# A change to a kernel

A Trainium2 kernel in Tile for eight cores. Each change is traced through the code before it is run; then its result is given, and at the end why.

## The inputs

From the reference program:

~~~python
kernel_name = 'mk_macaron_d1_jaxref_r4_2dcbd9'
~~~

The reference program's inputs, by name, type and shape, before any split over the cores:

~~~text
L0_attn_x: bfloat16 [8, 512, 512]
L0_attn_Wq: bfloat16 [512, 1024]
L0_attn_Wk: bfloat16 [512, 256]
L0_attn_Wv: bfloat16 [512, 128]
L0_attn_Wo: bfloat16 [512, 512]
L0_attn_lq1: bfloat16 [16, 32]
L0_attn_lq2: bfloat16 [16, 32]
L0_attn_lk1: bfloat16 [16, 32]
L0_attn_lk2: bfloat16 [16, 32]
L0_attn_rms_w: bfloat16 [32]
L0_ffn_router_w: bfloat16 [512, 16]
L0_ffn_router_b: bfloat16 [16]
L0_ffn_expert_w: bfloat16 [512, 512]
L0_ffn_expert_b: bfloat16 [512]
~~~

## The kernel

This version passes the check below. Parts that the changes do not touch are left out, as marked.

~~~python
import contextlib
import numpy as np
import ml_dtypes
import concourse.tile as tile
import concourse.bass as bass
from concourse import mybir
from concourse.libnrt import PhysicalAddress, get_dma_mask_from_physical, logical_to_physical_core_id
F32 = mybir.dt.float32
F16 = mybir.dt.float16
BF16 = mybir.dt.bfloat16
I32 = mybir.dt.int32
ALU = mybir.AluOpType
ACTF = mybir.ActivationFunctionType
AX = mybir.AxisListType
B, S, E, H, KVH, D = 8, 512, 512, 16, 4, 32
NE = 16
LAM_INIT = 0.8 - 0.6 * float(np.exp(-0.3 * 0))
NEG = -1e30
RG = [list(range(8))]
def input_shard_spec():
    return {"L0_attn_x": (("core_a", "core_b", "hbm"), None, None)}
def _consts():
# ... lines 23 to 68 left out
def kernel(tc, ins, outs):
# ... lines 70 to 80 left out
    with contextlib.ExitStack() as es:
        P1 = es.enter_context(tc.sbuf_pool(name="persist", bufs=1))
        W = es.enter_context(tc.sbuf_pool(name="work", bufs=2))
        W4 = es.enter_context(tc.sbuf_pool(name="work4", bufs=4))
        PE_ = es.enter_context(tc.psum_pool(name="pse", bufs=4))
        PD = es.enter_context(tc.psum_pool(name="psd", bufs=2))
        PM = es.enter_context(tc.psum_pool(name="psm", bufs=1))
        x_sb = P1.tile([128, 4, 512], BF16, name="x_sb")
        cb = P1.tile([128, cb_np.shape[1]], BF16, name="cb")
# ... lines 90 to 92 left out
        rw = P1.tile([128, 4, 16], BF16, name="rw")
        nc.scalar.dma_start(out=rw[:], in_=ins["L0_ffn_router_w"].rearrange("(c p) n -> p c n", p=128))
        rb = P1.tile([1, 16], BF16, name="rb")
        nc.scalar.dma_start(out=rb[:], in_=ins["L0_ffn_router_b"].rearrange("(o n) -> o n", o=1))
        warm = P1.tile([1, 2], F32, name="warm")
# ... lines 98 to 100 left out
        cf = P1.tile([128, cf_np.shape[1]], F32, name="cf")
        nc.sync.dma_start(out=cf[:], in_=cf_d[:])
        Wq = P1.tile([128, 4, 1024], BF16, name="Wq")
        for h in range(2):
            nc.sync.dma_start(out=Wq[:, :, 512 * h:512 * h + 512], in_=ins["L0_attn_Wq"][:, 512 * h:512 * h + 512].rearrange("(c p) n -> p c n", p=128))
        Wkv = P1.tile([128, 4, 400], BF16, name="Wkv")
# ... lines 107 to 109 left out
        rope = P1.tile([128, 4, 2, 64], F16, name="rope")
        nc.sync.dma_start(out=rope[:], in_=rope_d[:].rearrange("p (t s n) -> p t s n", t=4, s=2))
        We_t = P1.tile([128, 2048], BF16, name="We", tag="We")
        We = We_t[:, 0:2048].rearrange("p (c n) -> p c n", c=4)
        nc.sync.dma_start(out=We, in_=ins["L0_ffn_expert_w"].rearrange("(c p) n -> p c n", p=128))
        be = P1.tile([1, 512], BF16, name="be")
        nc.sync.dma_start(out=be[:], in_=ins["L0_ffn_expert_b"].rearrange("(o n) -> o n", o=1))
        cs = P1.tile([16, 388], F32, name="cs")
        nc.sync.dma_start(out=cs[:], in_=cs_d[:])
        ci = P1.tile([128, 8], I32, name="ci")
        nc.sync.dma_start(out=ci[:], in_=ci_d[:])
        c16 = P1.tile([128, 144], F16, name="c16")
        nc.sync.dma_start(out=c16[:], in_=c16_d[:])
        nc.sync.dma_start(out=cb[:, 256:], in_=cb_d[:, 256:])
        lq = P1.tile([16, 4, 32], BF16, name="lq")
        for i, nm in enumerate(["lq1", "lk1", "lq2", "lk2"]):
            nc.sync.dma_start(out=lq[:, i, :], in_=ins["L0_attn_" + nm][:, :])
        Wo = P1.tile([128, 4, 512], BF16, name="Wo")
        rmsw = P1.tile([128, 1], BF16, name="rmsw")
# ... lines 129 to 137 left out
        onecol = cf[:, 306:307]
# ... lines 139 to 149 left out
        def weight_prep():
            csr_ps = PM.tile([128, 16], F32, name="csr_ps", tag="mm")
            for c in range(4):
                nc.tensor.matmul(csr_ps[:], ones, rw[:, c, :], start=(c == 0), stop=(c == 3))
            rb_ps = PM.tile([128, 16], F32, name="rb_ps", tag="mm")
            nc.tensor.matmul(rb_ps[:], ones[0:1, :], rb[:], start=True, stop=True)
            csr = P1.tile([128, 16], F32, name="csr")
            nc.vector.tensor_scalar(out=csr[:], in0=csr_ps[:], scalar1=-1.0, scalar2=None, op0=ALU.mult)
            rbb = P1.tile([128, 16], F32, name="rbb")
            nc.vector.tensor_copy(rbb[:], rb_ps[:])
            state["csr"], state["rbb"] = csr, rbb
        def attn_prep():
            vt = P1.tile([128, 4, 4, 33], BF16, name="vt")
            nc.gpsimd.memset(vt[:], 1.0)
            kz = P1.tile([128, 4, 2, 512], F16, name="kz")
            nc.gpsimd.memset(kz[:], 0.0)
            state.update(kz=kz, vt=vt)
        def lambda_steps():
            rmsws = P1.tile([128, 1], F32, name="rmsws")
            nc.gpsimd.tensor_scalar(out=rmsws[:], in0=rmsw[:], scalar1=float(1.0 - LAM_INIT), scalar2=None, op0=ALU.mult)
            lp = W.tile([16, 2, 32], F32, name="lp")
# ... lines 171 to 173 left out
            ls = W.tile([16, 2], F32, name="ls")
            nc.vector.tensor_reduce(out=ls[:], in_=lp[:], axis=AX.X, op=ALU.add)
            le = W.tile([16, 2], F32, name="le")
            nc.scalar.activation(le[:], ls[:], ACTF.Exp)
            yield
            lamh = W.tile([16, 1], F32, name="lamh")
            nc.vector.scalar_tensor_tensor(out=lamh[:], in0=le[:, 0:1], scalar=LAM_INIT, in1=le[:, 1:2], op0=ALU.add, op1=ALU.subtract)
            lamr = W.tile([16, 4], F32, name="lamr")
            nc.vector.tensor_scalar(out=lamr[:], in0=lamoh[0:16, :], scalar1=lamh[:], scalar2=None, op0=ALU.mult)
            yield
            lam_ps = PD.tile([128, 4], F32, name="lam_ps", tag="dT")
            nc.tensor.matmul(lam_ps[:], lamsel[0:16, :], lamr[:], start=True, stop=True)
            lam = P1.tile([128, 4], F32, name="lam")
            nc.vector.tensor_copy(lam[:], lam_ps[:])
            lamc = P1.tile([128, 4, 2], F32, name="lamc")
# ... lines 189 to 191 left out
        def stats(tag):
            st = P1.tile([128, 4, 6], F32, name="st" + tag)
            state["st" + tag] = st
            mv = P1.tile([128, 4, 2], F32, name="mv" + tag)
            ve = P1.tile([128, 4], F32, name="ve" + tag)
            rstd = P1.tile([128, 4], F32, name="rstd" + tag)
            def f(t, src):
                nc.vector.bn_stats(st[:, t, :], src)
                nc.vector.bn_aggr(mv[:, t, :], st[:, t, :])
                nc.gpsimd.tensor_scalar(out=ve[:, t:t + 1], in0=mv[:, t, 1:2], scalar1=1e-5, scalar2=None, op0=ALU.add)
                nc.gpsimd.tensor_tensor(out=rstd[:, t:t + 1], in0=ve[:, t:t + 1], in1=mhalf[:, 0:1], op=ALU.pow)
            return f, mv, rstd
        def transpose_tile(sb, dst, t, eng):
            tp = PM.tile([128, 4, 128], BF16, name="tp", tag="mm")
            for c in range(4):
                nc.tensor.transpose(tp[:, c, :], sb[:, c * 128:(c + 1) * 128], ident)
            if eng is nc.scalar:
                eng.copy(dst[:, :, t * 128:(t + 1) * 128], tp[:])
            else:
                eng.tensor_copy(dst[:, :, t * 128:(t + 1) * 128], tp[:])
        class FFN:
            def __init__(self, tag):
                self.tag = tag
                self.sf, self.mv, self.rstd = stats(tag)
                self.st = state["st" + tag]
                self.Sx = P1.tile([128, 4, 16], F32, name="Sx" + tag)
                self.ST = P1.tile([16, 512], F32, name="ST" + tag, tag="ST")
            def pre_steps(self, t, l0):
                l1 = W.tile([128, 16], F32, name="l1")
                nc.vector.scalar_tensor_tensor(out=l1[:], in0=state["csr"][:], scalar=self.mv[:, t, 0:1], in1=l0, op0=ALU.mult, op1=ALU.add)
                yield
                l2 = W.tile([128, 16], F32, name="l2")
                nc.vector.scalar_tensor_tensor(out=l2[:], in0=l1[:], scalar=self.rstd[:, t:t + 1], in1=state["rbb"][:], op0=ALU.mult, op1=ALU.add)
                mx = W.tile([128, 1], F32, name="lmx")
                nc.vector.tensor_reduce(out=mx[:], in_=l2[:], axis=AX.X, op=ALU.max, negate=True)
                ex = W.tile([128, 16], F32, name="lexp")
                sm = W.tile([128, 1], F32, name="lsm")
                nc.scalar.activation(ex[:], l2[:], ACTF.Exp, bias=mx[:], scale=1.0, accum_out=sm[:])
                yield
                rs = W.tile([128, 1], F32, name="lrs")
                nc.vector.reciprocal(rs[:], sm[:])
                nc.vector.tensor_scalar(out=self.Sx[:, t, :], in0=ex[:], scalar1=rs[:], scalar2=None, op0=ALU.mult)
                stp = atb[0:16, 384:512]
                nc.tensor.transpose(stp, self.Sx[:, t, :], identf)
                yield
                nc.vector.tensor_copy(self.ST[:, t * 128:(t + 1) * 128], stp)
            def normed(self, t):
                nc.gpsimd.tensor_scalar(out=self.xn[:, t, :], in0=self.x[:, t, :], scalar1=self.mv[:, t, 0:1], scalar2=self.rstd[:, t:t + 1], op0=ALU.subtract, op1=ALU.mult)
            def turned(self, t):
                tr(self.xn[:, t, :], self.xT, t)
            def expert(self, t):
                u = PE_.tile([128, 512], F32, name="u", tag="en")
                for c in range(4):
                    nc.tensor.matmul(u[:], self.xT[:, c, t * 128:(t + 1) * 128], We[:, c, :], start=(c == 0), stop=False)
                nc.tensor.matmul(u[:], ones[0:1, :], be[:], start=False, stop=True)
                nc.scalar.mul(self.y[:, t, :], u[:], 0.5)
            def exchange(self):
                self.recv = P1.tile([16, 512], F32, name="recv" + self.tag, tag="recv")
                with tc.collective(replica_groups=RG, shared_outs=[self.recv[:]], sems=1) as cc:
                    (sem,) = cc.sems
                    inc = cc.remote_dma_broadcast_einops(self.recv[:], self.ST[:], remote_sem=sem, rearrange="R (S e) t -> S (R e) t")
                    cc.wait_inc(sem, inc, acquire=[self.recv[:]])
            def select(self, fill=lambda where: None):
                tag, recv = self.tag, self.recv
                vps = [PE_.tile([128, 512], F32, name="vps%d" % i, tag="en")[:] for i in range(2)]
                for r2 in range(2):
                    nc.tensor.matmul(vps[r2], selr[0:16, r2 * 128:(r2 + 1) * 128], recv[:], start=True, stop=True)
                vals_t = P1.tile([128, 1024], F32, name="vals" + tag, tag="vals")
# ... lines 260 to 263 left out
                NR = 6
                lo_i = P1.tile([128, NR + 1], I32, name="lo_i" + tag)
                thr_i = P1.tile([128, NR], I32, name="thr_i" + tag)
                bs_i = P1.tile([128, NR], I32, name="bs_i" + tag)
                nc.vector.memset(lo_i[:, 0:1], 0)
                for r in range(NR):
                    s = 26 - 4 * r
                    th = ci[:, 0:1] if r == 0 else thr_i[:, r:r + 1]
                    junk = P1.tile([128, 1024], BF16, name="junk", tag="dgx")
                    cnt = W.tile([128, 1], F16, name="cnt")
                    nc.vector.tensor_scalar(out=junk[:], in0=vals, scalar1=th.bitcast(F32), scalar2=0.0,
                                            op0=ALU.is_ge, op1=ALU.add, accum_out=cnt[:])
                    tot = PM.tile([128, 16], F32, name="tot", tag="mm")
# ... lines 277 to 282 left out
                    j2 = W.tile([128, 16], F32, name="j2")
                    idx = W.tile([128, 1], F32, name="idx")
# ... lines 285 to 292 left out
                tsel = W.tile([128, 2], F32, name="tsel")
                nc.vector.tensor_scalar(out=tsel[:], in0=ohe, scalar1=lo_i[:, NR:NR + 1].bitcast(F32), scalar2=None, op0=ALU.mult)
                tps = PM.tile([128, 2], F32, name="tps", tag="mm")
                nc.tensor.matmul(tps[:], pick, tsel[:], start=True, stop=True)
                tmine = P1.tile([128, 2], F32, name="tmine" + tag)
                nc.vector.tensor_copy(tmine[:], tps[:])
                tall = P1.tile([128, 8, 2], F32, name="tall" + tag)
# ... lines 300 to 304 left out
                ge = W.tile([128, 4, 16], F32, name="ge")
# ... lines 306 to 308 left out
                self.w = P1.tile([128, 4], F32, name="w" + tag)
                nc.vector.tensor_reduce(out=self.w[:], in_=ge[:], axis=AX.X, op=ALU.add)
        ET = mybir.EngineType
# ... lines 312 to 315 left out
        xrT = P1.tile([128, 4, 512], BF16, name="xrT", tag="xrT")
        lg = PM.tile([128, 4, 16], F32, name="lg1", tag="at")
        vxe = P1.tile([128, 4], F32, name="vxe")
        stdx = P1.tile([128, 4], F32, name="stdx")
        seq = [0, 1, 2, 3]
        for t in seq:
            nc.vector.bn_stats(st[:, t, :], x_sb[:, t, :])
            nc.vector.bn_aggr(mv[:, t, :], st[:, t, :])
            tp = PE_.tile([128, 4, 128], BF16, name="tpx", tag="en")
# ... lines 325 to 334 left out
        def keep_warm(n):
            wps = PD.tile([128, 512], F32, name="wps", tag="dT")
            for i in range(n):
                nc.tensor.matmul(wps[:], ident, x_sb[:, i % 4, :], start=True, stop=True)
        keep_warm(7)
        def b16(ap):
            return ap.unsqueeze(2).broadcast_to([128, 4, 16])
        xn = P1.tile([128, 4, 512], BF16, name="xn1", tag="x1a")
        def norm(eng, t):
            eng.tensor_scalar(out=xn[:, t, :], in0=x_sb[:, t, :], scalar1=mv[:, t, 0:1], scalar2=rstd[:, t:t + 1], op0=ALU.subtract, op1=ALU.mult)
        l1 = W.tile([128, 4, 16], F32, name="l1a")
# ... lines 346 to 349 left out
        mx = W.tile([128, 4], F32, name="mx4")
# ... lines 351 to 353 left out
        lgr = P1.tile([128, 4, 16], F32, name="lgr")
        nc.scalar.copy(lgr[:], lg[:])
        norm(nc.vector, 0)
        sm = W.tile([128, 4], F32, name="sm4")
        nc.vector.tensor_reduce(out=sm[:], in_=f1.Sx[:], axis=AX.X, op=ALU.add)
        nc.vector.reciprocal(sm[:], sm[:])
        nc.vector.tensor_tensor(out=f1.Sx[:], in0=f1.Sx[:], in1=b16(sm[:]), op=ALU.mult)
        stp = PM.tile([16, 4, 128], F32, name="stp1", tag="mm")
# ... lines 362 to 367 left out
        xnT = P1.tile([128, 4, 512], BF16, name="xnT", tag="xnT")
        ycT = P1.tile([128, 4, 512], BF16, name="ycT", tag="xrT")
        AB = P1.tile([128, 2, 4, 1408], F16, name="AB", tag="AB")
        y1 = P1.tile([128, 4, 512], F32, name="y1", tag="y")
        cov = P1.tile([128, 4], F32, name="cov")
        yr = P1.tile([128, 4, 16], F32, name="yr")
        sy = P1.tile([128, 2, 4], F32, name="sy")
        my = P1.tile([128, 4], F32, name="my")
        def tr(src, dst, t):
            tp = PD.tile([128, 4, 128], BF16, name="tpf", tag="dT")
            for c in range(4):
                nc.tensor.transpose(tp[:, c, :], src[:, c * 128:(c + 1) * 128], ident)
            nc.scalar.copy(dst[:, :, t * 128:(t + 1) * 128], tp[:])
        for t in range(1, 4):
            norm(nc.vector, t)
        for t in range(4):
            tr(xn[:, t, :], xnT, t)
        keep_warm(3)
        nc.gpsimd.tensor_tensor(out=stdx[:], in0=vxe[:], in1=rstd[:], op=ALU.mult)
        attn_prep()
        Rs, Ts, ycs = {}, {}, {}
        def proj(part, t, ci):
            T = ycT if part else xnT
            if ci == 0:
                Rs[part, t] = W.tile([128, 20, 64], F16, name="R", bufs=3)
            R = Rs[part, t]
            ps = PE_.tile([128, 512], F32, name="pj", tag="en")
            wn = 400 if ci == 2 else 512
            for c in range(4):
                wt = Wkv[:, c, 0:wn] if ci == 2 else Wq[:, c, 512 * ci:512 * ci + 512]
                nc.tensor.matmul(ps[:, 0:wn], T[:, c, t * 128:(t + 1) * 128], wt, start=(c == 0), stop=(c == 3))
            if ci < 2:
                nc.scalar.copy(R[:, 8 * ci:8 * ci + 8, :].rearrange("p h (a w i) -> p (h a) w i", a=2, w=2),
                               ps[:].rearrange("p (m i w) -> p m w i", i=16, w=2))
            else:
                nc.scalar.mul(R[:, 16:20, :].rearrange("p h (a w i) -> p (h a) w i", a=2, w=2),
                              ps[:, 0:256].rearrange("p (m i w) -> p m w i", i=16, w=2), float(1.0 / np.sqrt(D)))
                nc.scalar.copy(AB[:, part, t, 1280:1408], ps[:, 256:384])
                if part:
                    nc.scalar.copy(yr[:, t, :], ps[:, 384:400])
        def half(ap, w):
            return ap.rearrange("p h (a w i) -> p h a w i", a=2, w=2)[:, :, :, w, :]
        def q4(ap, a):
            return ap[:, 0:16, :].rearrange("p (g h) (a e) -> p a g h e", g=4, a=2)[:, a]
        def k4(ap):
            return ap[:, 16:20, :].rearrange("p g (a e) -> p g a e", a=2)
        def rope1(part, t):
            T1 = W.tile([128, 20, 64], F16, name="T1", bufs=3)
            T2 = W.tile([128, 20, 64], F16, name="T2", bufs=3)
            Ts[part, t] = T1, T2
            nc.vector.tensor_tensor(out=T1[:], in0=Rs[part, t][:], in1=rope[:, t, 0, :].unsqueeze(1).broadcast_to([128, 20, 64]), op=ALU.mult)
        def rope2(part, t):
            R = Rs.pop((part, t))
            T1, T2 = Ts.pop((part, t))
            sin = rope[:, t, 1, :].rearrange("p (a w i) -> p a w i", a=2, w=2)
            for w in range(2):
                nc.vector.tensor_tensor(out=half(T2[:], w), in0=half(R[:], 1 - w), in1=sin[:, :, w, :].unsqueeze(1).broadcast_to([128, 20, 2, 16]), op=ALU.mult)
            eng = nc.vector if (part, t) == (1, 3) else nc.gpsimd
            for a in range(2):
                eng.tensor_tensor(out=AB[:, part, t, 0:1024].rearrange("p (a h g e) -> p a g h e", a=2, h=4, g=4)[:, a], in0=q4(T1[:], a), in1=q4(T2[:], a), op=ALU.add)
            eng.tensor_tensor(out=AB[:, part, t, 1024:1280].rearrange("p (a g e) -> p g a e", a=2, g=4), in0=k4(T1[:]), in1=k4(T2[:]), op=ALU.add)
        def expert1(t):
            u = PD.tile([128, 512], F32, name="u1", tag="dT")
            for c in range(4):
                nc.tensor.matmul(u[:], xnT[:, c, t * 128:(t + 1) * 128], We[:, c, :], start=(c == 0), stop=False)
            nc.tensor.matmul(u[:], ones[0:1, :], be[:], start=False, stop=True)
            nc.scalar.activation(y1[:, t, :], u[:], ACTF.Copy, scale=0.5, accum_out=sy[:, 0, t:t + 1])
            sqj = W.tile([128, 512], BF16, name="sqj")
            nc.scalar.activation(sqj[:], u[:], ACTF.Square, scale=0.5, accum_out=sy[:, 1, t:t + 1])
        def centre(t):
            nc.vector.tensor_scalar(out=my[:, t:t + 1], in0=sy[:, 0, t:t + 1], scalar1=1.0 / 512, scalar2=None, op0=ALU.mult)
            ycs[t] = W.tile([128, 512], BF16, name="yc", bufs=4)
            nc.vector.tensor_scalar(out=ycs[t][:], in0=y1[:, t, :], scalar1=my[:, t:t + 1], scalar2=None, op0=ALU.subtract)
        def covar(t):
            cvj = W.tile([128, 512], BF16, name="cvj", tag="sqj")
            nc.vector.tensor_tensor_reduce(out=cvj[:], in0=xn[:, t, :], in1=ycs[t][:], scale=1.0, scalar=0.0, op0=ALU.mult, op1=ALU.add, accum_out=cov[:, t:t + 1])
        eeb = P1.tile([128, 16384], BF16, name="eeb", tag="big")
        ees = P1.tile([128, 8192], BF16, name="ees")
        order = [15, 7, 6, 14, 5, 4, 13, 3, 12, 2, 11, 1, 10, 0, 9, 8]
        def ee_view(j):
            if j >= 8:
                o = ((15 - j) % 4) * 4096
                return eeb[:, o:o + 4096].rearrange("p (g a n) -> p g a n", g=4, a=2)
            o = ((7 - j) % 4) * 2048
            return ees[:, o:o + 2048].rearrange("p (g a n) -> p g a n", g=4, a=2)
        def pad_init(j):
            n = 32 * (j + 1)
            nc.gpsimd.memset(ee_view(j)[:, :, :, n:128 * ((n + 127) // 128)], 0.0)
        peq, dvq, done = [], [], set()
        def P(name, need, f, *a):
            peq.append((name, need, f, a))
        def V(name, need, f, *a):
            dvq.append((name, need, f, a))
        def pA(t):
            for i in range(3):
                P("A%d%d" % (t, i), None, proj, 0, t, i)
        def pC(t):
            P("c%d" % t, "yc%d" % t, lambda: tr(ycs[t][:], ycT, t))
        def pB(t):
            for i in range(3):
                P("B%d%d" % (t, i), None, proj, 1, t, i)
        def pU(t):
            P("U%d" % t, None, expert1, t)
        def vR(p, t):
            V("R%d%d" % (p, t), "AB"[p] + "%d2" % t, rope1, p, t)
            V("S%d%d" % (p, t), None, rope2, p, t)
        def vA(t):
            vR(0, t)
        def vB(t):
            vR(1, t)
        def vY(t):
            V("yc%d" % t, "U%d" % t, centre, t)
        def vC(t):
            V("cv%d" % t, "U%d" % t, covar, t)
# ... lines 482 to 485 left out
        def run_v():
            name, need, f, a = dvq[0]
            if need and need not in done:
                return False
            dvq.pop(0)
            f(*a)
            done.add(name)
            return True
        def run_p():
            name, need, f, a = peq[0]
            while need and need not in done:
                if not run_v():
                    raise RuntimeError(name)
            peq.pop(0)
            f(*a)
            done.add(name)
        def lagged(k):
            if not dvq:
                return False
            need = dvq[0][1]
            if need and (need not in done or need in recent[-k:]):
                return False
            return run_v()
        recent = []
        def beat(npe, ndv, lag=1):
            for _ in range(npe):
                if peq:
                    recent.append(peq[0][0])
                    run_p()
                    if peq and peq[0][0][0] == "c" and peq[0][1] in done:
                        run_p()
            for _ in range(ndv):
                lagged(lag)
        def fill(where):
            if where == "wait":
                while peq:
                    beat(1, 1)
                while dvq:
                    run_v()
                keep_warm(8)
            elif where == "vps":
                beat(3, 1, 1)
            else:
                next(lams, None)
                beat(2, 2, 2)
                pad_init((14, 6, 13, 5, 12, 4)[where])
        while peq[0][0] != "A20":
            beat(1, 1)
        lams = lambda_steps()
        next(lams)
        f1.select(fill)
        vy = P1.tile([128, 4], F32, name="vy")
        nc.gpsimd.tensor_tensor(out=vy[:], in0=my[:], in1=my[:], op=ALU.mult)
        sqm = P1.tile([128, 4], F32, name="sqm")
# ... lines 540 to 543 left out
        al = P1.tile([128, 3, 4], F32, name="al")
# ... lines 545 to 551 left out
        qT = P1.tile([128, 2, 16, 4, 32], F16, name="qT")
        kz, vt, lam = state["kz"], state["vt"], state["lam"]
        dgx = P1.tile([128, 4, 2, 128], F16, name="dgx", tag="dgx")
# ... lines 555 to 557 left out
        def combine_k(t):
            ps = PE_.tile([128, 2, 128], F32, name="ck", tag="en")
            for a in range(2):
                for i in range(2):
                    nc.tensor.matmul(ps[:, a, :], AB[:, i, t, 1024 + 128 * a:1152 + 128 * a], dgx[:, t, i, :], start=(i == 0), stop=(i == 1))
            for g in range(4):
                pg = slice(32 * g, 32 * g + 32)
                dst = kz[pg, g, :, 128 * t:128 * t + 128]
                if t % 2:
                    nc.vector.tensor_copy(dst, ps[pg, :, :])
                else:
                    nc.scalar.copy(dst, ps[pg, :, :])
        def combine_q(t, a, pool, tag):
            ps = pool.tile([128, 4, 128], F32, name="cq", tag=tag)
            for h in range(4):
                o = 512 * a + 128 * h
                for i in range(2):
                    nc.tensor.matmul(ps[:, h, :], AB[:, i, t, o:o + 128], dgx[:, t, i, :], start=(i == 0), stop=(i == 1))
            dst = qT[:, a, 4 * t:4 * t + 4, :, :]
            src = ps[:].rearrange("p h (j q) -> p j h q", q=32)
            if a:
                nc.scalar.copy(dst, src)
            else:
                nc.vector.tensor_copy(dst, src)
        def combine_v():
            ps = PD.tile([128, 4, 128], F32, name="cv", tag="dT")
            for t in range(4):
                for i in range(2):
                    nc.tensor.matmul(ps[:, t, :], dgx[:, t, i, :], AB[:, i, t, 1280:1408], start=(i == 0), stop=(i == 1))
            nc.scalar.copy(vt[:, :, :, 0:32], ps[:].rearrange("p t (g d) -> p t g d", g=4))
# ... lines 588 to 591 left out
        def combine_rest():
            for t in (1, None, 2, 0):
                if t is None:
                    combine_v()
                    yield
                else:
                    for a in range(2):
                        combine_q(t, a, PD, "dT")
                        yield
        x1 = y1
        nbase = P1.tile([128, 4, 16], F32, name="nbase")
        WoT = P1.tile([128, 4, 4, 128], BF16, name="WoT", tag="xrT")
        Wor = P1.tile([128, 4, 16], BF16, name="Wor")
        def router_side():
            nb = W.tile([128, 4, 16], F32, name="nb")
            for t in range(4):
                nc.vector.scalar_tensor_tensor(out=nb[:, t, :], in0=csr[:], scalar=my[:, t:t + 1], in1=yr[:, t, :], op0=ALU.mult, op1=ALU.subtract)
            for t in range(4):
                nc.vector.scalar_tensor_tensor(out=nbase[:, t, :], in0=nb[:, t, :], scalar=f1.w[:, t:t + 1], in1=lgr[:, t, :], op0=ALU.mult, op1=ALU.subtract)
            yield
            for h in range(4):
                tp = PM.tile([128, 4, 128], BF16, name="tpw", tag="mm")
                for c in range(4):
                    nc.tensor.transpose(tp[:, c, :], Wo[:, h, 128 * c:128 * c + 128], ident)
                yield
                nc.vector.tensor_copy(WoT[:, h], tp[:])
                yield
            wps = PM.tile([128, 4, 16], F32, name="wor_ps", tag="mm")
            for h in range(4):
                for c in range(4):
                    nc.tensor.matmul(wps[:, h, :], WoT[:, h, c, :], rw[:, c, :], start=(c == 0), stop=(c == 3))
            yield
            nc.vector.tensor_copy(Wor[:], wps[:])
        def residual():
            for t in range(4):
                nc.gpsimd.tensor_scalar(out=x1[:, t, :], in0=y1[:, t, :], scalar1=f1.w[:, t:t + 1], scalar2=None, op0=ALU.mult)
                yield
                nc.gpsimd.tensor_tensor(out=x1[:, t, :], in0=x1[:, t, :], in1=x_sb[:, t, :], op=ALU.add)
                yield
        x2 = P1.tile([128, 4, 512], F32, name="x2", tag="Wq")
        Z2all = P1.tile([128, 16, 4], F32, name="Z2all")
        Zall = P1.tile([128, 16, 4, 2], F32, name="Zall")
        lamc = state["lamc"]
        f2 = FFN("f2")
        J = {}
        ans = P1.tile([128, 4, 4, 4, 32], BF16, name="ans", tag="xnT")
        atb = PM.tile([128, 512], F32, name="atb", tag="at")
        slots = [0]
        def att_view():
            slots[0] ^= 1
            o = 132 * slots[0]
            return atb[:, o:o + 132].rearrange("p (g d) -> p g d", g=4)
        def units(j):
            k = 4 if j < 4 else 2 if j < 8 else 1
            return [list(range(g, g + k)) for g in range(0, 4, k)]
        def s1a(j, gs):
            n = 32 * (j + 1)
            k = len(gs)
            if gs[0] == 0:
                J[j] = dict(nmx=W4.tile([128, 4, 2], F32, name="nmxf", bufs=8), ee=ee_view(j))
            d = J[j]
            d["en%d" % gs[0]] = en = []
            for a in range(2):
                e = PE_.tile([128, k, 512 // k], F32, name="en", tag="en")
# ... lines 656 to 659 left out
        def s1max(j, gs):
            d = J[j]
            n = 32 * (j + 1)
            g0, k = gs[0], len(gs)
            for a, m in ((0, min(n, 64)), (1, n)):
                nc.vector.tensor_reduce(out=d["nmx"][:, g0:g0 + k, a], in_=d["en%d" % g0][a][:, :, 0:m], axis=AX.X, op=ALU.max, negate=True)
                yield
        def s1b(j, gs):
            d = J[j]
            n = 32 * (j + 1)
            en = d["en%d" % gs[0]]
            for a in range(2):
                for i, g in enumerate(gs):
                    nc.scalar.activation(d["ee"][:, g, a, 0:n], en[a][:, i, 0:n], ACTF.Exp, bias=d["nmx"][:, g, a:a + 1], scale=1.0, accum_out=Zall[:, j, g, a:a + 1])
        def small(j):
            d = J[j]
            ee = d["ee"]
            d["rz"] = rz = W4.tile([128, 4, 2], F32, name="rzf", bufs=8)
# ... lines 678 to 680 left out
            es = W.tile([128, 4, 2, 32], F32, name="es")
            nc.gpsimd.tensor_tensor(out=es[:], in0=ee[:, :, :, 0:32], in1=rz[:].unsqueeze(3).broadcast_to([128, 4, 2, 32]), op=ALU.mult)
            ds = W.tile([128, 4, 32], F32, name="ds", bufs=3)
# ... lines 684 to 686 left out
            d["dg"] = dg = W4.tile([128, 4, 128], BF16, name="dg")
# ... lines 688 to 690 left out
            d["nM"] = nM = W4.tile([128, 4], F32, name="nMf", bufs=8)
# ... lines 692 to 696 left out
        def prep_t(j, gs):
            d = J[j]
            n = 32 * (j + 1)
            npad = 128 * ((n + 127) // 128)
            k = len(gs)
            d["t%d" % gs[0]] = t_ = W4.tile([128, k, 512 // k], BF16, name="t_")
            wait_s2.append((j, gs))
            for i, g in enumerate(gs):
                nc.vector.tensor_scalar(out=t_[:, i, 0:npad], in0=d["ee"][:, g, 1, 0:npad], scalar1=d["rz"][:, g, 1:2], scalar2=d["nM"][:, g:g + 1], op0=ALU.mult, op1=ALU.add)
                yield
        def s2(j, gs):
            d = J[j]
            nch = (j + 4) // 4
            k = len(gs)
            ee, dg, t_ = d["ee"], d["dg"], d["t%d" % gs[0]]
            d["dT"] = dT = PD.tile([128, k, 4 // k, 128], F32, name="dT", tag="dT")
            for i, g in enumerate(gs):
                for ch in range(nch):
                    last = ch == nch - 1
                    cs = slice(128 * ch, 128 * ch + 128)
                    nc.tensor.matmul(dT[:, i, ch, :], ee[:, g, 0, cs], dg[:, g, :], start=True, stop=False)
                    nc.tensor.matmul(dT[:, i, ch, :], t_[:, i, cs], ident, start=False, stop=not last)
                    if last:
                        nc.tensor.matmul(dT[:, i, ch, :], mk[:, j % 4, :], ident, start=False, stop=True)
        def s2a(j, gs):
            d = J[j]
            nch = (j + 4) // 4
            k = len(gs)
            d["PT%d" % gs[0]] = PT = W4.tile([128, k, 4 // k, 128], BF16, name="PT")
            nc.scalar.activation(PT[:, :, 0:nch, :], d["dT"][:, :, 0:nch, :], ACTF.Exp)
        def s2b(j, gs):
            d = J[j]
            nch = (j + 4) // 4
            PT = d["PT%d" % gs[0]]
            if gs[0] == 0:
                d["att"] = att_view()
            for i, g in enumerate(gs):
                for ch in range(nch):
                    nc.tensor.matmul(d["att"][:, g, :], PT[:, i, ch, :], vt[:, ch, g, :], start=(ch == 0), stop=(ch == nch - 1))
        def slow1(j, g):
            n = 32 * (j + 1)
            if g == 0:
                J[j] = dict(nmx=W4.tile([128, 4, 2], F32, name="nmx"), Z=W4.tile([128, 4, 2], F32, name="Z"), ee=[])
# ... lines 740 to 743 left out
            tiles = [PE_.tile([128, 512], F32, name="en", tag="en")[:, 0:n] for a in range(2)]
            for a in range(2):
                nc.tensor.matmul(tiles[a], qT[:, a, j, :, :].rearrange("p h q -> p (h q)"), kz[:, g, a, 0:n], start=True, stop=False)
                nc.tensor.matmul(tiles[a][:, n - 32:n], ident, m32, start=False, stop=True)
            for a in range(2):
                nc.vector.tensor_reduce(out=d["nmx"][:, g, a:a + 1], in_=tiles[a], axis=AX.X, op=ALU.max, negate=True)
            for a in range(2):
                nc.scalar.activation(ee[:, a, 0:n], tiles[a], ACTF.Exp, bias=d["nmx"][:, g, a:a + 1], scale=1.0, accum_out=d["Z"][:, g, a:a + 1])
            nc.gpsimd.tensor_tensor(out=ee[:, 0, n - 32:n], in0=ee[:, 0, n - 32:n], in1=m32f, op=ALU.add)
            d["ee"].append(ee)
        def slow_small(j):
            d = J[j]
            Z = d["Z"]
            d["rz"] = rz = W4.tile([128, 4, 2], F32, name="rz")
            nc.vector.reciprocal(rz[:], Z[:])
            d["c"] = c_ = W4.tile([128, 4], F32, name="cc_")
            zl = W4.tile([128, 4], F32, name="zl")
            nc.gpsimd.tensor_tensor(out=zl[:], in0=Z[:, :, 0], in1=lam[:], op=ALU.mult)
            nc.gpsimd.tensor_tensor(out=c_[:], in0=zl[:], in1=rz[:, :, 1], op=ALU.mult)
            d["M"] = W4.tile([128, 4], F32, name="M")
            d["att"] = att_view()
        def slow2(j, g):
# ... lines 766 to 770 left out
            if gi == 0:
                d["dT"] = PD.tile([128, 2, 4, 128], BF16, name="dT", tag="dT")
                d["PT"] = W.tile([128, 2, 4, 128], BF16, name="PTs", tag="R", bufs=3)
            dT, PT, ee, M, rz = d["dT"], d["PT"], d["ee"][g], d["M"], d["rz"]
            dd = W.tile([128, 512], BF16, name="dd", tag="T1", bufs=3)
            e1c = W.tile([128, 512], BF16, name="e1c", tag="T1", bufs=3)
            (nc.gpsimd if j < 8 else nc.vector).tensor_scalar(out=e1c[:, 0:n], in0=ee[:, 1, 0:n], scalar1=d["c"][:, g:g + 1], scalar2=None, op0=ALU.mult)
            nc.vector.tensor_tensor(out=dd[:, 0:n], in0=ee[:, 0, 0:n], in1=e1c[:, 0:n], op=ALU.subtract)
            nc.vector.tensor_reduce(out=M[:, g:g + 1], in_=dd[:, 0:n], axis=AX.X, op=ALU.max)
            dn = W.tile([128, 512], BF16, name="dn", tag="T2", bufs=3)
            if npad > n:
                nc.gpsimd.memset(dn[:, n:npad], NEG)
            nc.vector.tensor_scalar(out=dn[:, 0:n], in0=dd[:, 0:n], scalar1=M[:, g:g + 1], scalar2=rz[:, g, 0:1], op0=ALU.subtract, op1=ALU.mult)
            for ch in range(nch):
# ... lines 785 to 791 left out
        T = {}
        def light(j, drain=lambda: False):
            t = j // 4
            av = W.tile([128, 4, 33], F32, name="av", bufs=3)
            nc.vector.tensor_copy(av[:], J[j]["att"])
            del J[j]
            sq = W.tile([128, 4, 32], F32, name="sq", tag="ds", bufs=3)
            (nc.vector if drain() else nc.gpsimd).tensor_tensor(out=sq[:], in0=av[:, :, 0:32], in1=av[:, :, 0:32], op=ALU.mult)
            z2 = W4.tile([128, 4], F32, name="z2")
            nc.vector.scalar_tensor_tensor(out=z2[:], in0=av[:, :, 32], scalar=1e-8, in1=av[:, :, 32], op0=ALU.mult, op1=ALU.mult)
            yield "lag"
            ss = W4.tile([128, 4], F32, name="ss")
            nc.vector.tensor_reduce(out=ss[:], in_=sq[:], axis=AX.X, op=ALU.add)
            yield
            nc.vector.scalar_tensor_tensor(out=ss[:], in0=ss[:], scalar=1.0 / 32, in1=z2[:], op0=ALU.mult, op1=ALU.add)
            nc.gpsimd.tensor_tensor(out=ss[:], in0=ss[:], in1=mhalf[:, 0:4], op=ALU.pow)
            nc.gpsimd.tensor_copy(Z2all[:, j, :], av[:, :, 32])
            yield "lag"
            if not drain():
                yield "lag"
            nc.vector.tensor_tensor(out=ans[:, t, j % 4], in0=av[:, :, 0:32], in1=ss[:].unsqueeze(2).broadcast_to([128, 4, 32]), op=ALU.mult)
            T[t] = T.get(t, 0) + 1
            yield
        def s3(t):
            an = ans[:, t]
            aT = PM.tile([128, 4, 4, 32], BF16, name="aT", tag="mm")
            for jj in range(4):
                nc.tensor.transpose(aT[:, jj, :, :].rearrange("p h q -> p (h q)"), an[:, jj, :, :].rearrange("p g d -> p (g d)"), ident)
            yield
            aTs = W.tile([128, 4, 4, 32], BF16, name="aTs", tag="yc", bufs=4)
            nc.vector.tensor_scalar(out=aTs[:].rearrange("p h j q -> p j h q"), in0=aT[:], scalar1=state["rmsws"][:], scalar2=None, op0=ALU.mult)
            yield
            lg2 = atb[:, 264 + 16 * (t % 2):280 + 16 * (t % 2)]
            for h in range(4):
                nc.tensor.matmul(lg2, aTs[:, h, :, :].rearrange("p j q -> p (j q)"), Wor[:, h, :], start=(h == 0), stop=(h == 3))
            op = PM.tile([128, 512], F32, name="op", tag="mm")
            for h in range(4):
                nc.tensor.matmul(op[:], aTs[:, h, :, :].rearrange("p j q -> p (j q)"), Wo[:, h, :], start=(h == 0), stop=(h == 3))
            yield
            l0 = W.tile([128, 16], F32, name="l0")
            nc.vector.tensor_tensor(out=l0[:], in0=lg2, in1=nbase[:, t, :], op=ALU.subtract)
            nc.vector.tensor_tensor(out=x2[:, t, :], in0=op[:], in1=x1[:, t, :], op=ALU.add)
            yield
            f2.sf(t, x2[:, t, :])
            yield
            yield from f2.pre_steps(t, l0[:])
        ready, wait_s2, wait_av, smalls, lights, heavy = [], [], [], [], [], []
        sides = [combine_rest(), router_side(), residual()]
        def slot(nxt, cur):
            s2u = wait_s2.pop(0) if wait_s2 else None
            if nxt:
                s1a(*nxt)
            if s2u:
                s2(*s2u)
            if cur:
                s1b(*cur)
            if s2u:
                s2a(*s2u)
            avu = wait_av.pop(0) if wait_av else None
            if avu:
                s2b(*avu)
            lanes = []
            if nxt:
                lanes.append(s1max(*nxt))
            lanes += smalls + lights
            if avu and avu[1][-1] == 3:
                ln = light(avu[0], lambda: not (todo or smalls or ready))
                next(ln)
                lights.append(ln)
            if ready and len(wait_s2) < 2:
                lanes.append(prep_t(*ready.pop(0)))
            for sd in list(sides):
                if next(sd, "end") == "end":
                    sides.remove(sd)
            left = 4 if not nxt else 2 if len(heavy) > 1 else 1
            while lanes or (heavy and left):
                for ln in list(lanes):
                    r = next(ln, "end")
                    if r == "end":
                        for q in (smalls, lights):
                            if ln in q:
                                q.remove(ln)
                        for t in [t for t in T if T[t] == 4]:
                            del T[t]
                            heavy.append(s3(t))
                    if r is not None:
                        lanes.remove(ln)
                if heavy and left:
                    left -= 1
                    if next(heavy[0], "end") == "end":
                        heavy.pop(0)
            if cur and cur[1][-1] == 3:
                smalls.append(small(cur[0]))
            if s2u:
                wait_av.append(s2u)
        todo = [(j, u) for j in order for u in units(j)]
        s1a(*todo[0])
        for _ in s1max(*todo[0]):
            pass
        while todo:
            u = todo.pop(0)
            slot(todo[0] if todo else None, u)
        while smalls or ready or wait_s2 or wait_av or lights or heavy:
            slot(None, None)
        manual.close()
        ok1 = W.tile([128, 128], F32, name="ok1")
        zf = Zall[:].rearrange("p a b c -> p (a b c)")
        nc.vector.tensor_scalar(out=ok1[:], in0=zf, scalar1=1e-30, scalar2=None, op0=ALU.is_ge)
        okc = W.tile([128, 2], F32, name="okc")
        nc.vector.tensor_scalar(out=zf, in0=zf, scalar1=1e20, scalar2=None, op0=ALU.is_le)
        nc.vector.tensor_tensor(out=ok1[:], in0=ok1[:], in1=zf, op=ALU.mult)
        nc.vector.tensor_reduce(out=okc[:, 0:1], in_=ok1[:], axis=AX.X, op=ALU.add)
        z2v = Z2all[:]
        ok2 = W.tile([128, 2, 16, 4], F32, name="ok2")
        nc.vector.tensor_scalar(out=ok2[:, 0], in0=z2v, scalar1=1e-15, scalar2=None, op0=ALU.is_ge)
        nc.vector.tensor_scalar(out=ok2[:, 1], in0=z2v, scalar1=1e16, scalar2=None, op0=ALU.is_le)
        nc.vector.tensor_tensor(out=ok2[:, 0], in0=ok2[:, 0], in1=ok2[:, 1], op=ALU.mult)
        nc.vector.tensor_reduce(out=okc[:, 1:2], in_=ok2[:, 0], axis=AX.XY, op=ALU.add)
        okp = PM.tile([1, 2], F32, name="okp", tag="mm")
        nc.tensor.matmul(okp[:], onecol, okc[:], start=True, stop=True)
        oks = W.tile([1, 1], F32, name="oks")
        nc.vector.tensor_reduce(out=oks[:], in_=okp[:], axis=AX.X, op=ALU.add)
        bad = W.tile([1, 1], I32, name="bad")
        nc.vector.tensor_scalar(out=bad[:], in0=oks[:], scalar1=float(128 * 192) - 0.5, scalar2=None, op0=ALU.is_lt)
        badr = nc.values_load(bad[:], min_val=0, max_val=1)
        with tc.If(badr == 1):
            for j in range(17):
# ... lines 919 to 934 left out
        f2.y = P1.tile([128, 4, 512], F32, name="yf2", tag="AB")
        f2.x = x2
        f2.xn = P1.tile([128, 4, 512], BF16, name="xn2", tag="x1a")
        f2.xT = P1.tile([128, 4, 512], BF16, name="xnT2", tag="xrT")
        for t in range(2):
            f2.normed(t)
        def fill2(r):
            if r in ("wait", "vps"):
                return
            if r < 2:
                f2.normed(r + 2)
            if r < 4:
                f2.turned(r)
            if 1 <= r < 5:
                f2.expert(r - 1)
        f2.select(fill2)
        x3 = P1.tile([128, 4, 512], BF16, name="x3", tag="x_sb")
# ... lines 952 to 954 left out
        every = P1.tile([128, 8, 4, 512], BF16, name="every", tag="big")
        with tc.collective(replica_groups=RG, shared_outs=[every[:]], sems=4) as cc:
            for arm in tc.SwitchCoreId([mybir.EngineType.Pool]):
                rank = arm.logical % 8
                if not rank:
                    cc.wait_entry_barrier(synchronizes=[every[:]])
                phys = [PhysicalAddress.from_phys(logical_to_physical_core_id(arm.logical - rank + r, arm.node_id_4), node_id=arm.node_id_4) for r in range(8)]
                for t in range(4):
                    if rank:
                        cc.remote_dma(every[:, rank, t, :], x3[:, t, :], remote_sem=cc.sems[t], pid=phys[0].pnc, routing_id=phys[0].rid,
                                      dma_engine_mask=get_dma_mask_from_physical(phys[rank].phys, phys[0].phys))
                    else:
                        inc = sum(get_dma_mask_from_physical(phys[r].phys, phys[0].phys).bit_count() for r in range(1, 8))
                        cc.wait_inc(cc.sems[t], inc, acquire=[every[:, :, t, :]])
# ... lines 969 to 973 left out
~~~

## The check

Each version is built for the chip and then run in the instruction-level simulator with its race detector on. The run must end, and the outputs must be finite and agree with the reference within bounds. A version can fail by a data race, a semaphore race, a deadlock, NaN or inf, wrong values, a read of memory that it has not written, or a refusal by the build. The simulator fills memory that was never written with NaN and refuses most reads of bytes that still belong to an earlier tile. Tile gives a tile its slot at its first write; tiles of one tag take their slots in the order in which the code first writes them, while other ready work may be reordered; a deadlock over slots is found when the kernel is built. The race detector takes semaphore waits and drains, with what follows from them, as order. Queue order serves between TensorE's matmuls and transposes, except in the row-tile case below; on another engine it does not order a compute instruction's write after an earlier compute instruction's read, whatever the distance. It also counts as data races, when nothing orders them, two engines on one PSUM bank and 32-partition quadrant, reads included; two matmuls from different row tiles of one tiling mode into one bank and quadrant; and two Pool instructions in which different Q7 cores both read or both write the same 16 partitions, the cores being counted from each operand's start partition. A wait on an engine's compute instruction covers its earlier compute instructions. Most reads of SBUF or PSUM bytes last written under another tensor's name are refused, padding included.

## Change 1, to the kernel above

~~~diff
--- before.py
+++ after.py
@@ -443,7 +443,7 @@
             nc.vector.tensor_tensor_reduce(out=cvj[:], in0=xn[:, t, :], in1=ycs[t][:], scale=1.0, scalar=0.0, op0=ALU.mult, op1=ALU.add, accum_out=cov[:, t:t + 1])
         eeb = P1.tile([128, 16384], BF16, name="eeb", tag="big")
         ees = P1.tile([128, 8192], BF16, name="ees")
-        order = [15, 7, 6, 14, 5, 4, 13, 3, 12, 2, 11, 1, 10, 0, 9, 8]
+        order = [15, 7, 6, 14, 5, 4, 13, 3, 2, 12, 1, 0, 11, 10, 9, 8]
         def ee_view(j):
             if j >= 8:
                 o = ((15 - j) % 4) * 4096
@@ -790,13 +790,14 @@
                     for ch in range(nch):
                         nc.tensor.matmul(d["att"][:, gg, :], PT[:, k, ch, :], vt[:, ch, gg, :], start=(ch == 0), stop=(ch == nch - 1))
         T = {}
+        slow = []
         def light(j, drain=lambda: False):
             t = j // 4
             av = W.tile([128, 4, 33], F32, name="av", bufs=3)
             nc.vector.tensor_copy(av[:], J[j]["att"])
             del J[j]
             sq = W.tile([128, 4, 32], F32, name="sq", tag="ds", bufs=3)
-            (nc.vector if drain() else nc.gpsimd).tensor_tensor(out=sq[:], in0=av[:, :, 0:32], in1=av[:, :, 0:32], op=ALU.mult)
+            (nc.vector if drain() and not slow else nc.gpsimd).tensor_tensor(out=sq[:], in0=av[:, :, 0:32], in1=av[:, :, 0:32], op=ALU.mult)
             z2 = W4.tile([128, 4], F32, name="z2")
             nc.vector.scalar_tensor_tensor(out=z2[:], in0=av[:, :, 32], scalar=1e-8, in1=av[:, :, 32], op0=ALU.mult, op1=ALU.mult)
             yield "lag"
@@ -827,6 +828,8 @@
             op = PM.tile([128, 512], F32, name="op", tag="mm")
             for h in range(4):
                 nc.tensor.matmul(op[:], aTs[:, h, :, :].rearrange("p j q -> p (j q)"), Wo[:, h, :], start=(h == 0), stop=(h == 3))
+            if not (todo or smalls or ready or wait_s2 or wait_av or slow):
+                keep_warm(10)
             yield
             l0 = W.tile([128, 16], F32, name="l0")
             nc.vector.tensor_tensor(out=l0[:], in0=lg2, in1=nbase[:, t, :], op=ALU.subtract)
@@ -835,7 +838,38 @@
             f2.sf(t, x2[:, t, :])
             yield
             yield from f2.pre_steps(t, l0[:])
-        ready, wait_s2, wait_av, smalls, lights, heavy = [], [], [], [], [], []
+        bad = W.tile([1, 1], I32, name="bad")
+        def check():
+            ok1 = W.tile([128, 128], F32, name="ok1")
+            zf = Zall[:].rearrange("p a b c -> p (a b c)")
+            nc.vector.tensor_scalar(out=ok1[:], in0=zf, scalar1=1e-30, scalar2=None, op0=ALU.is_ge)
+            okc = W.tile([128, 2], F32, name="okc")
+            ok3 = W.tile([128, 128], F32, name="ok3")
+            nc.vector.tensor_scalar(out=ok3[:], in0=zf, scalar1=1e28, scalar2=None, op0=ALU.is_le)
+            yield
+            nc.vector.tensor_tensor(out=ok1[:], in0=ok1[:], in1=ok3[:], op=ALU.mult)
+            yield
+            nc.vector.tensor_reduce(out=okc[:, 0:1], in_=ok1[:], axis=AX.X, op=ALU.add)
+            while lights or wait_av:
+                yield "lag"
+            z2v = Z2all[:]
+            ok2 = W.tile([128, 2, 16, 4], F32, name="ok2")
+            nc.vector.tensor_scalar(out=ok2[:, 0], in0=z2v, scalar1=1e-15, scalar2=None, op0=ALU.is_ge)
+            nc.vector.tensor_scalar(out=ok2[:, 1], in0=z2v, scalar1=1e16, scalar2=None, op0=ALU.is_le)
+            yield
+            nc.vector.tensor_tensor(out=ok2[:, 0], in0=ok2[:, 0], in1=ok2[:, 1], op=ALU.mult)
+            yield
+            nc.vector.tensor_reduce(out=okc[:, 1:2], in_=ok2[:, 0], axis=AX.XY, op=ALU.add)
+            yield
+            okp = atb[0:1, 300:302]
+            nc.tensor.matmul(okp, onecol, okc[:], start=True, stop=True)
+            yield "lag"
+            oks = W.tile([1, 1], F32, name="oks")
+            nc.vector.tensor_reduce(out=oks[:], in_=okp, axis=AX.X, op=ALU.add)
+            yield
+            nc.vector.tensor_scalar(out=bad[:], in0=oks[:], scalar1=float(128 * 192) - 0.5, scalar2=None, op0=ALU.is_lt)
+            yield
+        ready, wait_s2, wait_av, smalls, lights, heavy, checks = [], [], [], [], [], [], []
         sides = [combine_rest(), router_side(), residual()]
         def slot(nxt, cur):
             s2u = wait_s2.pop(0) if wait_s2 else None
@@ -853,7 +887,7 @@
             lanes = []
             if nxt:
                 lanes.append(s1max(*nxt))
-            lanes += smalls + lights
+            lanes += smalls + lights + checks
             if avu and avu[1][-1] == 3:
                 ln = light(avu[0], lambda: not (todo or smalls or ready))
                 next(ln)
@@ -874,6 +908,8 @@
                         for t in [t for t in T if T[t] == 4]:
                             del T[t]
                             heavy.append(s3(t))
+                        if ln in checks:
+                            checks.remove(ln)
                     if r is not None:
                         lanes.remove(ln)
                 if heavy and left:
@@ -891,29 +927,17 @@
         while todo:
             u = todo.pop(0)
             slot(todo[0] if todo else None, u)
-        while smalls or ready or wait_s2 or wait_av or lights or heavy:
+        warmed = False
+        while smalls or ready or wait_s2 or wait_av or lights or heavy or checks:
+            if not (smalls or checks or warmed) and len(ready) < 2:
+                checks.append(check())
+            if not (ready or wait_s2 or wait_av or warmed):
+                keep_warm(6)
+                warmed = True
             slot(None, None)
         manual.close()
-        ok1 = W.tile([128, 128], F32, name="ok1")
-        zf = Zall[:].rearrange("p a b c -> p (a b c)")
-        nc.vector.tensor_scalar(out=ok1[:], in0=zf, scalar1=1e-30, scalar2=None, op0=ALU.is_ge)
-        okc = W.tile([128, 2], F32, name="okc")
-        nc.vector.tensor_scalar(out=zf, in0=zf, scalar1=1e20, scalar2=None, op0=ALU.is_le)
-        nc.vector.tensor_tensor(out=ok1[:], in0=ok1[:], in1=zf, op=ALU.mult)
-        nc.vector.tensor_reduce(out=okc[:, 0:1], in_=ok1[:], axis=AX.X, op=ALU.add)
-        z2v = Z2all[:]
-        ok2 = W.tile([128, 2, 16, 4], F32, name="ok2")
-        nc.vector.tensor_scalar(out=ok2[:, 0], in0=z2v, scalar1=1e-15, scalar2=None, op0=ALU.is_ge)
-        nc.vector.tensor_scalar(out=ok2[:, 1], in0=z2v, scalar1=1e16, scalar2=None, op0=ALU.is_le)
-        nc.vector.tensor_tensor(out=ok2[:, 0], in0=ok2[:, 0], in1=ok2[:, 1], op=ALU.mult)
-        nc.vector.tensor_reduce(out=okc[:, 1:2], in_=ok2[:, 0], axis=AX.XY, op=ALU.add)
-        okp = PM.tile([1, 2], F32, name="okp", tag="mm")
-        nc.tensor.matmul(okp[:], onecol, okc[:], start=True, stop=True)
-        oks = W.tile([1, 1], F32, name="oks")
-        nc.vector.tensor_reduce(out=oks[:], in_=okp[:], axis=AX.X, op=ALU.add)
-        bad = W.tile([1, 1], I32, name="bad")
-        nc.vector.tensor_scalar(out=bad[:], in0=oks[:], scalar1=float(128 * 192) - 0.5, scalar2=None, op0=ALU.is_lt)
         badr = nc.values_load(bad[:], min_val=0, max_val=1)
+        slow.append(1)
         with tc.If(badr == 1):
             for j in range(17):
                 for g in range(4):
@@ -932,6 +956,7 @@
         manual = contextlib.ExitStack()
         manual.enter_context(tc.manual_schedule(engines={ET.PE, ET.Activation, ET.DVE, ET.Pool}))
         f2.exchange()
+        keep_warm(8)
         f2.y = P1.tile([128, 4, 512], F32, name="yf2", tag="AB")
         f2.x = x2
         f2.xn = P1.tile([128, 4, 512], BF16, name="xn2", tag="x1a")
~~~

### Trace

1. The diff, in order.
   - `order`: moves 2 before 12, and 1 and 0 before 11. Touches the `ee_view` slots, `dg`, `av`, `ds`, `att_view`.
   - `light`: `slow = []`; the `sq` engine choice also tests `slow`.
   - `s3`: `keep_warm(10)` after `op`, tag "dT".
   - `check()`: the tail test becomes a generator. New `ok3`; bound 1e28; `okp` moves to `atb[0:1, 300:302]`; `bad` is allocated early.
   - `slot`: a `checks` lane and its removal.
   - Drain loop: appends `check()`, `keep_warm(6)`; the old block goes; `slow.append(1)`.
   - After `f2.exchange()`: `keep_warm(8)`.

2. `order` and ee slots. `(15 - j) % 4` gives 15,14,13,12 slots 0..3 and 11,10,9,8 slots 0..3. Likewise 7..4, then 3..0. The new order keeps every first user ahead of its second. One slot per unit: last units end at 15:4, 7:6, 6:8, 14:12, 5:14, 4:16, 13:20, 3:21, 2:22, 12:26, 1:27, 0:28, 11:32, 10:36, 9:40, 8:44. If `small` takes one slot, preps run 4: 20-21, 13: 22-25, 3: 26, 2: 27, 12: 28-31, 1: 32, 0: 33, 11: 34-37. Is a slot overwritten in program before its reader? `s1b(0)` is in slot 28, and the last `s2(4)` in slot 22. `s1b(8)` runs from 41, and `s2(12)` ends at 32. Readers come earlier in the code, so the tracked dependence points forward.

3. Rings under the new order. `dg` has 4 buffers: 12's is taken at slot 27 and needs 4's, freed at 22. `av` has 3 buffers: lights start at 13:27, 3:28, 2:29, 12:33, and each lasts to start+3. The three-deep moment at 29 fits, and 13 is done at 30 before 12 begins at 33. Then 12:33, 1:34, 0:35, 11:39 fits too. `small` is partly left out, so its `ds` span is not counted.

4. `att_view` alternates columns 0:132 and 132:264. `s2b(3)` and its copy to `av` are both issued in slot 28, and `s2b(2)` follows in 29 on the other half. No overwrite ahead of the copy in the code.

5. `okp` in `atb`. Columns 300:302 lie outside att (0:264), lg2 (264:296) and stp (384:512). Its start clears written-bits in the bank for quadrant 0; the Trainium skill's PSUM page says a second start harms only a group still open there. Each att group, the four lg2 matmuls and the transpose are issued without a yield inside, so none is open on the in-order PE. Across engines, `atb` is one tile, whose same-bank accesses are serialized. Operands `onecol` [128,1] and `okc` [128,2] give [1,2], which is fully written.

6. `keep_warm` calls. They write a "dT" tile of [128,512] F32, one bank, with no reader, from `ident` and `x_sb`. The first write waits for the older dT's release, whose readers are earlier in the code. The call after the exchange precedes `x3`, which takes the "x_sb" slot later, so `x_sb` is still live.

7. Zall in `check()`. The check is appended only in the drain loop, after `todo` is empty, so every fast-path `s1b` with its `accum_out` into Zall is already issued. The results go to `ok3`, and Zall is not overwritten. This half closes.

8. Z2all in `check()`. Its printed fast-path writer is `nc.gpsimd.tensor_copy(Z2all[:, j, :], av[:, :, 32])` in `light(j)`; the allocation has no fill beside it. The check reads all of `Z2all[:]` after `while lights or wait_av: yield "lag"`. Does that loop hold until `light(8)`?

9. Let the preps of j=8 (four units u0..u3) fall in slots a..a+3. Among these slots, at loop top `len(ready) < 2` first holds before slot a+3, where `ready` is [u3]; before a+2 it holds two units. `smalls` is empty because `small(8)` supplied those units. This assumes `small` fills `ready` at its end, which its left-out lines do not show, though the preps need its last product `nM`. So `check()` joins the lanes in slot a+3.

10. Slot a+3, by hand. `s2u` = u2. `avu = wait_av.pop(0)` takes u1, and `wait_av` is now empty, since `wait_av.append(s2u)` comes only at the end of the slot. `ready.pop(0)` takes u3 before the lane loop, so `ready` is empty. Work is FIFO, so 9's last prep is at a-1 or earlier and `light(9)` starts at a+1 or earlier. In a+2 it passes its first lag, computes `ss` and copies Z2all column 9, then lags.

11. Lanes in a+3 are `light(9)`, `check`, `prep_t(u3)`.
   - Trip 1: `drain()` is true (todo, smalls and ready are all empty), so `light(9)` writes `ans` and yields None; the check does `ok1`, `ok3` and yields.
   - Trip 2: `light(9)` ends and `lights.remove(ln)` empties `lights`; the check multiplies and yields.
   - Trip 3: the check reduces into `okc`, then tests `lights or wait_av`, and both are empty.

   It does not lag. It goes on to `is_ge` over `z2v = Z2all[:]`.

12. Where is `light(8)` then? u3 is prepped in a+3, `s2` in a+4, `s2b` and `light(8)` in a+5, and the Z2all copy for column 8 in a+6. The waiting test omits `wait_s2` and the prep in flight, exactly where u3 sits. So `Z2all[:, 8, :]` is read about three slots before it is written in program order. A dependence tracked by program order makes the later write wait for the read, and does not reorder them. An earlier `light(9)` leaves `lights` empty just the same.

13. Consequence. Z2all is a "persist" tile under its own tag, so column 8 holds memory never written, which the simulator fills with NaN. The comparisons would give finite flags and probably force `bad`, so an output need not show it; the read itself is the fault.

14. Remaining places. `bad` is written by the check before `values_load`, since the loop runs until `checks` is empty. `slow` changes only the engine of `sq`, and both of its operands are in SBUF. The removed block's one extra "mm" tile leaves no reader behind. These close.

15. Weighing. The slot, ring and bank questions close. The early read of column 8 follows from list states in printed code on every schedule, subject to `small` filling `ready` at its end. The forecast is a read of unwritten memory, with NaN on the way as the nearest other label.

Verdict before the run: it reads memory that it has not written, or goes out of bounds (chance of passing: 17 in 100).

### Result

The version read memory that it had not written, or went out of bounds.

~~~text
concourse.bass_interp.WorkerFailure: Worker process crashed during simulation: 1 (exit code 1), 2 (exit code 1), 3 (exit code 1), 4 (exit code 1), 5 (exit code 1), 6 (exit code 1), 7 (exit code 1), 8 (exit code 1)
Worker 1 raised RuntimeError: Attempt to read data for sbuf tensor Z2all_848 (id: 137) accessed memory that's partially uninitialized
(The other workers' errors are in this exception's `raised`, and on stderr.)
~~~

## Trying a fix

Steps 8 to 12 found it: the partially uninitialized `Z2all_848` is `Z2all`, its column 8 unwritten. Adding `wait_s2` would still miss u3 held in `s2u`; `J` keeps key 8 until `light(8)` deletes it and joins `lights`, so the wait must test `J or lights`.

~~~diff
--- before.py
+++ after.py
@@ -851,5 +851,5 @@
             yield
             nc.vector.tensor_reduce(out=okc[:, 0:1], in_=ok1[:], axis=AX.X, op=ALU.add)
-            while lights or wait_av:
+            while J or lights:
                 yield "lag"
             z2v = Z2all[:]
~~~

`J` holds each unit from `s1a` until its light starts, and `lights` holds it past the `Z2all` copy, so all sixteen columns precede the read. `J` empties, so the loop ends, and `warmed` is set before the check finishes, so no second check joins. The check now interleaves with the last `s3` in `atb`, whose groups are unbroken. A hidden race, or a fault in the left-out lines, remains the smaller risk. Chance of passing: 84 in 100.

The patched version passed the check.

The run confirms the gate: with `while J or lights`, `check()` reads `Z2all` after its last column is issued, and nothing else failed in this check; the patched version was not run on a chip. The patch cures the fault and keeps every part of the change. The word "must" before the run was too strict: the read has only to be issued after the last `Z2all` copy, so a count of the copies issued would serve too. `lights` holds the check past that point, through `light(8)`'s later `ans` multiply. The guard before `keep_warm(10)` likewise misses a unit held in `s2u`, which is harmless there.

## Why change 1 failed

Tile orders accesses as the code issues them, so a read issued before a write is never moved behind it; the write waits for the read instead. The old block was issued after the drain loop, with every light finished, and that protected it.

On a chip the comparisons would take whatever SBUF held, so this early `check()` would judge stale bytes for one j.

The trace in hindsight. The forecast was right. Steps 10 to 12 decided it. One clause of step 14 is false: `slow` changes not only the engine of `sq`, since `s3` also tests it before `keep_warm(10)`; this does not touch the fault. The slot arithmetic of steps 2, 3 and 9 rests on `small`, partly left out; step 9 says so, and step 11 shows the same emptiness without exact slot numbers. Step 13's effect on `bad` is a guess that the run does not reach. The patched version keeps the new `order`, the `keep_warm` calls and `okp` in `atb`, so the doubts in steps 2 to 6 are settled for this check.

To carry over. When a tail check becomes a generator interleaved with a pipeline, verify that its gate covers every stage where an item can sit before its write is issued, including the one in hand between two lists, or counts the writes issued.
